# A change to a kernel

A Trainium2 kernel in raw Bass. Each change is traced through the code before it is run; then its result is given, and at the end why.

## The inputs

From the reference program:

~~~python
kernel_name = 'mk_gnn_resnorm_d2_gnn_r8_156d92'
~~~

The reference program's inputs, by name, type and shape:

~~~text
x: float32 [6250, 128]
src: int32 [106250]
dst: int32 [106250]
L0_gnn_W_in: float32 [128, 256]
L0_gnn_b_in: float32 [256]
L0_gnn_router_W: float32 [3, 512, 8]
L0_gnn_router_b: float32 [3, 8]
L0_gnn_weak_W: float32 [3, 4, 256, 256]
L0_gnn_weak_b: float32 [3, 4, 256]
L0_gnn_strong_W1: float32 [3, 4, 256, 512]
L0_gnn_strong_b1: float32 [3, 4, 512]
L0_gnn_strong_W2: float32 [3, 4, 512, 256]
L0_gnn_strong_b2: float32 [3, 4, 256]
L0_gnn_conf_W: float32 [3, 256, 1]
L0_gnn_conf_b: float32 [3, 1]
L0_gnn_W_out: float32 [256, 128]
L0_gnn_b_out: float32 [128]
L1_gnn_W1: float32 [128, 128]
L1_gnn_a_src1: float32 [4, 32]
L1_gnn_a_dst1: float32 [4, 32]
L1_gnn_b1: float32 [128]
L1_gnn_W2: float32 [128, 128]
L1_gnn_a_src2: float32 [1, 128]
L1_gnn_a_dst2: float32 [1, 128]
L1_gnn_b2: float32 [128]
~~~

## The kernel

This version passes the check below. Parts that the changes do not touch are left out, as marked.

~~~python
import concourse.bass as bass
from concourse import mybir
from contextlib import ExitStack
F32 = mybir.dt.float32
BF16 = mybir.dt.bfloat16
I32 = mybir.dt.int32
U32 = mybir.dt.uint32
ALU = mybir.AluOpType
ACT = mybir.ActivationFunctionType
AX = mybir.AxisListType
P = 128
N = 6250
E = 106250
GROUPS = -(-N // P)
NP = GROUPS * P
ET = 832
EP = ET * P
DUMMY = NP
IN, H, LAYERS = 128, 256, 3
LOOPS = 3750
NW, NS = 4, 4
NE = NW + NS
HEADS, HID = 4, 32
HC = HID + 1
GW = HEADS * HC + HEADS
SLOTS = 4
RING = 32
UNITS = RING // SLOTS
RUN = 64
COLS = GROUPS * RUN + RUN
UMAX = (E + GROUPS * 2 * SLOTS + RING) // SLOTS
CAP = UMAX * SLOTS + RUN
STRIDE = 22
HIST = 8
LOWEST = -1.5e38
DUMMY_SCORE = -1.0e38
EPS_LN = 1e-5
EPS_GAT = 1e-16
def w(eng, sem, value):
    if not (isinstance(value, int) and value <= 0):
        eng.wait_ge(sem, value)
def gnn_kernel(nc, x, src, dst, W_in, b_in, router_W, router_b, weak_W, weak_b, strong_W1, strong_b1,
               strong_W2, strong_b2, conf_W, conf_b, W_out, b_out, W1, a_src1, a_dst1, b1, W2, a_src2,
               a_dst2, b2, out):
    ctx = ExitStack()
    with ctx:
        def sb(name, shape, dt=F32):
            return ctx.enter_context(nc.sbuf_tensor(name, shape, dt))
        def sem(name):
            return ctx.enter_context(nc.semaphore(name))
        def dram(name, shape, dt=F32):
            return nc.dram_tensor(name, shape, dt, kind="Internal").ap()
# ... lines 53 to 56 left out
        PART_ROWS = (0, 32, 64)
        h_res = sb("h_res", [P, GROUPS, H])
        x_res = sb("x_res", [P, GROUPS, IN])
# ... lines 60 to 68 left out
        run_raw = wbuf[:, 0:GROUPS * RUN].bitcast(I32).rearrange("p (g k) -> p g k", k=RUN)
        slots_sb = wbuf[:, GROUPS * RUN:GROUPS * RUN + COLS].bitcast(I32)
# ... lines 71 to 109 left out
        cum_at = sb("cum_at", [1, GROUPS + 2], I32)
# ... lines 111 to 135 left out
        part = sb("part", [P, H])
        strong = [sb(f"strong{i}", [P, NS, 4, P]) for i in range(2)]
        weak = sb("weak", [P, NW, H])
        room = [t[:].rearrange("p s c n -> p (s c n)") for t in strong]
# ... lines 140 to 145 left out
        logit = sb("logit", [P, NE + 1])
        top = sb("top", [P, 8])
        top_at = sb("top_at", [P, 8], U32)
        top_f = sb("top_f", [P, 2])
        ex_in = sb("ex_in", [P, 2])
        ex = sb("ex", [P, 2])
        gate_n = sb("gate_n", [P, 4])
        gate_ab = sb("gate_ab", [P, 2, NE])
        gates = sb("gates", [P, NE])
        gates_t = [sb(f"gates_t{i}", [NE, P]) for i in range(2)]
        x1 = [sb(f"x1_{i}", [P, IN]) for i in range(2)]
        x1_t = [sb(f"x1_t{i}", [P, IN]) for i in range(2)]
        ln_st = sb("ln_st", [P, 6])
        ln_of = sb("ln_of", [P, 2])
        ln_mv = sb("ln_mv", [P, GROUPS, 2])
        ln_r = sb("ln_r", [P, 3, GROUPS])
        ad_cur = sb("ad_cur", [P, HEADS])
        score = sb("score", [P, SLOTS + 1, HEADS])
        m_new = sb("m_new", [P, HEADS])
        shifted = sb("shifted", [P, SLOTS + 1, HEADS])
        gacc = sb("gacc", [P, HEADS, HC])
        rden = sb("rden", [P, HEADS])
        def bank(name):
            return ctx.enter_context(nc.psum_tensor(name, [P, 512], F32))
        ps_w1 = [bank("ps_w1a"), bank("ps_w1b")]
        ps_weak = [bank("ps_weak_a"), bank("ps_weak_b")]
        ps_gate = bank("ps_gate")
        ps_moe = bank("ps_moe")
        ps_tr = bank("ps_tr")
        ps_sum = bank("ps_sum")
        acc = ps_sum[:, 0:H]
        s_const, s_ints, s_par, s_xin, s_dummy, s_wts = (sem(n) for n in (
            "s_const", "s_ints", "s_par", "s_xin", "s_dummy", "s_wts"))
        s_keys, s_1h, s_1h_used, s_hist, s_tot, s_pre, s_off, s_offT = (sem(n) for n in (
            "s_keys", "s_1h", "s_1h_used", "s_hist", "s_tot", "s_pre", "s_off", "s_offT"))
        s_bkt, s_bsum, s_bscan, s_below, s_base, s_own, s_rank, s_meta, s_scat, s_perm = (sem(n) for n in (
            "s_bkt", "s_bsum", "s_bscan", "s_below", "s_base", "s_own", "s_rank", "s_meta", "s_scat", "s_perm"))
        s_runs, s_hperm, s_xperm, s_degp, s_degT, s_kmax, s_cumP, s_cum, s_slots, s_slotst, s_long, s_longrun, s_longst = (sem(n) for n in (
            "s_runs", "s_hperm", "s_xperm", "s_degp", "s_degT", "s_kmax", "s_cumP", "s_cum", "s_slots",
            "s_slotst", "s_long", "s_longrun", "s_longst"))
        s_xc, s_xT, s_xTs, s_h0, s_h0s, s_h0st, s_prep, s_prepP = (sem(n) for n in (
            "s_xc", "s_xT", "s_xTs", "s_h0", "s_h0s", "s_h0st", "s_prep", "s_prepP"))
        gathered = [sem(f"gathered{u}") for u in range(UNITS)]
        staged = [sem(f"staged{h}") for h in range(2)]
        half_begun, arrived, round_gathered, ring_free, table_done = (sem(n) for n in (
            "half_begun", "arrived", "round_gathered", "ring_free", "table_done"))
        hcur_ready, agg_ready, opT_ready, opT_copied = sem("hcur_ready"), sem("agg_ready"), sem("opT_ready"), sem("opT_copied")
        logits_ready, logits_copied, top_ready, exp_ready, gates_ready = (sem(n) for n in (
            "logits_ready", "logits_copied", "top_ready", "exp_ready", "gates_ready"))
        w1_ready, relu_ready, gated, w2_ready = sem("w1_ready"), sem("relu_ready"), sem("gated"), sem("w2_ready")
        weak_ready, weak_copied, weak_added = sem("weak_ready"), sem("weak_copied"), sem("weak_added")
        bcast_ready, gatesT_ready, gatesT_copied, h_done = sem("bcast_ready"), sem("gatesT_ready"), sem("gatesT_copied"), sem("h_done")
        hout_ready, houtT_ready, houtT_copied, b_out_ready, z_ready, var_ready, rstd_ready = (sem(n) for n in (
            "hout_ready", "houtT_ready", "houtT_copied", "b_out_ready", "z_ready", "var_ready", "rstd_ready"))
        x1_ready, x1T_ready, x1T_copied, ones_set, row_ready, row_done = (sem(n) for n in (
            "x1_ready", "x1T_ready", "x1T_copied", "ones_set", "row_ready", "row_done"))
        shift_ready, p_ready, neg_ready, nexp_ready, z_done = (sem(n) for n in (
            "shift_ready", "p_ready", "neg_ready", "nexp_ready", "z_done"))
        s_out = sem("s_out")
        block = ctx.enter_context(nc.Block())
        n_par = [0]
        def units_of(eng, g):
            return (eng.value_load(cum[0:1, bass.ds(g, 1)], min_val=0, max_val=UMAX),
                    eng.value_load(cum[0:1, bass.ds(g + 1, 1)], min_val=2, max_val=UMAX))
        def all_units(eng):
            return eng.value_load(cum[0:1, GROUPS:GROUPS + 1], min_val=UNITS, max_val=UMAX)
        WT_DMAS = 2 * 2 + 4 + 1
        PAR_DMAS = 5 + 3 + 4 * LAYERS + 2 * (2 + 2 * HEADS)
        @block.sync
        def _(sp):
            sp.dma_start(dst_i[:], dst.rearrange("(p t) -> p t", p=P)).then_inc(s_ints, 16)
            sp.dma_start(x_res[:], x.rearrange("(g p) n -> p g n", p=P)).then_inc(s_xin, 16)
            sp.wait_ge(s_prep, 1)
            def par(o, i):
                sp.dma_start(o, i).then_inc(s_par, 16)
                n_par[0] += 1
# ... lines 222 to 255 left out
            sp.dma_start(perm[:], meta_tab.rearrange("(p g) c -> p g c", p=P)).then_inc(s_perm, 16)
            sp.wait_ge(s_slots, 1)
            sp.dma_start(slot_tab[:, 0:COLS], slots_sb).then_inc(s_slotst, 16)
            sp.wait_ge(s_long, 1)
            total = all_units(sp)
            bodies = total // UNITS
# ... lines 262 to 286 left out
        def _(pool):
# ... lines 288 to 328 left out
            for g in range(GROUPS):
                pool.indirect_dma_start(out=run_raw[:, g, :], out_offset=None, in_=src.rearrange("(a e) -> a e", a=1),
                                        in_offset=bass.IndirectOffsetOnAxis(ap=perm[:, g, 1:2], axis=1))\
                    .then_inc(gathered[UNITS - 1] if g < SLOTS else s_runs, 16)
            pool.wait_ge(s_h0st, 16 * GROUPS)
            for g in range(GROUPS):
                pool.indirect_dma_start(out=h_res[:, g, :], out_offset=None, in_=hidden_tab[0],
                                        in_offset=bass.IndirectOffsetOnAxis(ap=perm[:, g, 0:1], axis=0)).then_inc(s_hperm, 16)
            pool.wait_ge(s_slotst, 16)
            pool.wait_ge(s_cum, 1)
            most = pool.value_load(cum[0:1, GROUPS + 1:GROUPS + 2], min_val=1, max_val=E)
            with pool.If(most > RUN // SLOTS):
                with pool.Fori(0, GROUPS) as g:
# ... lines 342 to 345 left out
                    with pool.Fori(c0, c1) as c:
# ... lines 347 to 351 left out
                        pool.indirect_dma_start(out=long_raw[:], out_offset=None, in_=src.rearrange("(a e) -> a e", a=1),
                                                in_offset=bass.IndirectOffsetOnAxis(ap=long_idx[:, 0:1], axis=1)).then_inc(s_longrun, 16)
                        pool.wait_ge(s_longrun, c * 16 + 16)
                        nc.gpsimd.tensor_tensor(long_raw[:], long_raw[:], long_dummy[:], ALU.subtract)
                        pool.drain()
# ... lines 357 to 362 left out
                        pool.drain()
                        pool.dma_start(slot_tab[:, bass.ds(c * SLOTS, SLOTS)], long_raw[:]).then_inc(s_longst, 16)
                        nc.gpsimd.tensor_scalar(long_off[:, 0:1], long_off[:, 0:1], float(SLOTS), None, ALU.add)
                        nc.gpsimd.tensor_scalar(long_off[:, 1:2], long_off[:, 1:2], float(-SLOTS), None, ALU.add)
                        pool.wait_ge(s_longst, c * 16 + 16)
            pool.drain().then_inc(s_long, 1)
            pool.wait_ge(s_dummy, 16 * (LAYERS + 4))
            total = all_units(pool)
            bodies = total // UNITS
            for r in range(LAYERS + 2):
# ... lines 373 to 389 left out
                if r == LAYERS - 1:
                    for g in range(GROUPS):
                        pool.indirect_dma_start(out=x_res[:, g, :], out_offset=None, in_=x,
                                                in_offset=bass.IndirectOffsetOnAxis(ap=perm[:, g, 0:1], axis=0)).then_inc(s_xperm, 16)
                for g in range(GROUPS):
                    ids = bass.IndirectOffsetOnAxis(ap=perm[:, g, 0:1], axis=0)
                    if r < LAYERS - 1:
                        pool.wait_ge(h_done, r * GROUPS + g + 1)
                        pool.indirect_dma_start(out=hidden_tab[r + 1], out_offset=ids, in_=h_res[:, g, :], in_offset=None)\
                            .then_inc(table_done, 16)
# ... lines 400 to 410 left out
        def _(dve):
# ... lines 412 to 490 left out
            nc.vector.tensor_copy(deg_p[:], perm[:, :, 2])
            dve.drain().then_inc(s_degp, 1)
            nc.vector.tensor_copy(loop_cap[:], perm[:, :, 0])
            dve.drain()
# ... lines 495 to 499 left out
            nc.vector.reciprocal(rdeg[:], rdeg[:])
            dve.wait_ge(s_degT, 1)
            nc.vector.tensor_reduce(kmax[:], ps_tr[0:GROUPS, 256:384], AX.X, ALU.max)
            dve.drain()
# ... lines 504 to 507 left out
            nc.vector.tensor_copy(kmax[:], kmax_i[:])
            dve.drain().then_inc(s_kmax, 1)
            dve.wait_ge(s_cumP, 1)
            nc.vector.tensor_copy(cum_f[:, 0:GROUPS + 1], ps_sum[0:1, 128:128 + GROUPS + 1])
            nc.vector.tensor_reduce(cum_f[:, GROUPS + 1:GROUPS + 2], ps_sum[0:1, 256:256 + GROUPS], AX.X, ALU.max)
            dve.drain()
            nc.vector.tensor_copy(cum[:], cum_f[:])
            nc.vector.tensor_scalar(cum_at[:], cum_f[:], float(SLOTS), float(COLS - RUN), ALU.mult, ALU.min)
            dve.drain()
            nc.vector.tensor_scalar(cum[:, GROUPS:GROUPS + 1], cum_f[:, GROUPS:GROUPS + 1], float(UNITS - 1), None, ALU.add)
            dve.drain()
            nc.vector.tensor_scalar(cum[:, GROUPS:GROUPS + 1], cum[:, GROUPS:GROUPS + 1], UNITS.bit_length() - 1,
                                    UNITS.bit_length() - 1, ALU.logical_shift_right, ALU.logical_shift_left)
            dve.drain().then_inc(s_cum, 1)
            dve.wait_ge(s_h0s, GROUPS)
            nc.vector.tensor_tensor(run_m.rearrange("p (g k) -> p g k", k=RUN), iota[:, 0:RUN].unsqueeze(1).to_broadcast([P, GROUPS, RUN]),
                                    deg_p[:].unsqueeze(2).to_broadcast([P, GROUPS, RUN]), ALU.is_lt)
            dve.wait_ge(gathered[UNITS - 1], 16 * SLOTS)
            dve.wait_ge(s_runs, 16 * (GROUPS - SLOTS))
            nc.vector.tensor_scalar(run_f, run_raw.rearrange("p g k -> p (g k)"), float(-DUMMY), None, ALU.add)
            dve.drain()
            nc.vector.tensor_tensor(run_f, run_f, run_m, ALU.mult)
            dve.drain()
            nc.vector.tensor_scalar(run_raw.rearrange("p g k -> p (g k)"), run_f, float(DUMMY), None, ALU.add)
            with dve.Fori(0, GROUPS) as g:
                at = dve.value_load(cum_at[0:1, bass.ds(g, 1)], min_val=0, max_val=COLS - RUN)
                dve.drain()
                nc.vector.tensor_copy(slots_sb[:, bass.ds(at, RUN)], run_raw[:, bass.ds(g, 1), :].rearrange("p a k -> p (a k)"))
            dve.drain().then_inc(s_slots, 1)
            total = all_units(dve)
            def aggregate(r, g):
                n = g + r * GROUPS
                c0, c1 = units_of(dve, g)
                dve.drain()
                nc.vector.memset(acc, 0.0)
                with dve.Fori(total * r + c0, total * r + c1) as q:
                    dve.drain()
                    dve.wait_ge(arrived, q + (r + 2))
                    nc.vector.tensor_reduce(part[:], ring[:, bass.ds((q % UNITS) * SLOTS, SLOTS), :].rearrange("p s n -> p n s"),
                                            AX.X, ALU.add).then_inc(ring_free, 1)
                    dve.drain()
                    nc.vector.tensor_tensor(acc, acc, part[:], ALU.add)
                dve.drain()
                w(dve, opT_ready, n)
                nc.vector.tensor_scalar(agg[:], acc, rdeg[:, bass.ds(g, 1)], None, ALU.mult).then_inc(agg_ready, 1)
            def gate_experts(r, g, odd):
                n = g + r * GROUPS
                dve.wait_ge(bcast_ready, n + 1)
                for s in range(NS):
                    dve.wait_ge(relu_ready, n * NS + (s + 1))
                    nc.vector.tensor_tensor(strong[odd][:, s, :, :], strong[odd][:, s, :, :],
                                            ps_gate[:, s * P:(s + 1) * P].unsqueeze(1).to_broadcast([P, 4, P]), ALU.mult).then_inc(gated, 1)
                dve.wait_ge(weak_copied, n + 1)
                nc.vector.tensor_reduce(part[:], weak[:].rearrange("p e n -> p n e"), AX.X, ALU.add).then_inc(weak_added, 1)
                dve.drain()
                hg = h_res[:, bass.ds(g, 1), :].rearrange("p a n -> p (a n)")
                nc.vector.tensor_tensor(hg, hg, part[:], ALU.add)
            def add_strong(r, g):
                dve.drain()
                dve.wait_ge(w2_ready, g + (r * GROUPS + 1))
                hg = h_res[:, bass.ds(g, 1), :].rearrange("p a n -> p (a n)")
                nc.vector.tensor_tensor(hg, hg, ps_moe[:, 0:H], ALU.add).then_inc(h_done, 1)
            def choose(r, g):
                n = g + r * GROUPS
                dve.wait_ge(logits_copied, n + 1)
                nc.vector.tensor_scalar(ex_in[:, 1:2], logit[:, NE:NE + 1], -1.0, None, ALU.mult)
                nc.vector.max(top[:], logit[:, 0:NE])
                dve.drain()
                nc.vector.max_index(top_at[:], top[:], logit[:, 0:NE])
                nc.vector.tensor_tensor(ex_in[:, 0:1], top[:, 1:2], top[:, 0:1], ALU.subtract)
                dve.drain().then_inc(top_ready, 1)
                nc.vector.tensor_copy(top_f[:], top_at[:, 0:2])
                dve.drain()
                dve.wait_ge(exp_ready, n + 1)
                nc.vector.tensor_scalar(gate_n[:, 0:2], ex[:], 1.0, None, ALU.add)
                dve.drain()
                nc.vector.reciprocal(gate_n[:, 0:2], gate_n[:, 0:2])
                dve.drain()
                nc.vector.tensor_tensor(gate_n[:, 2:3], gate_n[:, 0:1], gate_n[:, 1:2], ALU.mult)
                dve.drain()
                nc.vector.tensor_tensor(gate_n[:, 3:4], gate_n[:, 2:3], ex[:, 0:1], ALU.mult)
                dve.drain()
                for k in range(2):
                    nc.vector.tensor_scalar(gate_ab[:, k, :], iota[:, 0:NE], top_f[:, k:k + 1], gate_n[:, 2 + k:3 + k], ALU.is_equal, ALU.mult)
                dve.drain()
                nc.vector.tensor_tensor(gates[:], gate_ab[:, 0, :], gate_ab[:, 1, :], ALU.add).then_inc(gates_ready, 1)
            dve.wait_ge(s_hperm, 16 * GROUPS)
            for r in range(LAYERS):
                def step(g, odd):
                    aggregate(r, g)
                    add_strong(r, g - 3)
                    gate_experts(r, g - 2, odd)
                    choose(r, g - 1)
                aggregate(r, 0)
                aggregate(r, 1)
                choose(r, 0)
                aggregate(r, 2)
                gate_experts(r, 0, 0)
                choose(r, 1)
                with dve.Fori(0, (GROUPS - 3) // 2) as i:
                    step(i * 2 + 3, 1)
                    step(i * 2 + 4, 0)
                add_strong(r, GROUPS - 3)
                gate_experts(r, GROUPS - 2, 1)
                choose(r, GROUPS - 1)
                gate_experts(r, GROUPS - 1, 0)
                add_strong(r, GROUPS - 2)
                add_strong(r, GROUPS - 1)
            def moments(g):
                dve.drain()
                nc.vector.bn_stats(ln_st[:], x_res[:, bass.ds(g, 1), :].rearrange("p a n -> p (a n)"))
                dve.drain()
                nc.vector.bn_aggr(ln_of[:], ln_st[:])
                dve.drain()
                nc.vector.tensor_copy(ln_mv[:, bass.ds(g, 1), :].rearrange("p a n -> p (a n)"), ln_of[:])
            def all_rstd(count):
                dve.drain()
                nc.vector.tensor_scalar(ln_r[:, 0, :], ln_mv[:, :, 1], EPS_LN, None, ALU.add).then_inc(var_ready, 1)
                dve.wait_ge(rstd_ready, count)
            nc.vector.memset(gat_rows, 1.0).then_inc(ones_set, 1)
            dve.wait_ge(s_xperm, 16 * GROUPS)
            def residual(g, odd):
                xg = x_res[:, bass.ds(g, 1), :].rearrange("p a n -> p (a n)")
                dve.wait_ge(b_out_ready, g + 1)
                nc.vector.tensor_tensor(xg, ps_weak[odd][:, 0:IN], xg, ALU.add).then_inc(z_ready, 1)
                moments(g)
            with dve.Fori(0, GROUPS // 2) as i:
                residual(i * 2, 0)
                residual(i * 2 + 1, 1)
            residual(GROUPS - 1, 0)
            all_rstd(1)
            def normalize(g, odd):
                xg = x_res[:, bass.ds(g, 1), :].rearrange("p a n -> p (a n)")
                return nc.vector.tensor_scalar(xg, xg, ln_mv[:, bass.ds(g, 1), 0:1].rearrange("p a n -> p (a n)"),
                                               ln_r[:, 2, bass.ds(g, 1)], ALU.subtract, ALU.mult)
            def x1_row(g, odd, before):
                if before:
                    dve.wait_ge(x1T_ready, g - 1)
                normalize(g, odd)
                dve.drain()
                nc.vector.tensor_copy(x1[odd][:], x_res[:, bass.ds(g, 1), :].rearrange("p a n -> p (a n)")).then_inc(x1_ready, 1)
            x1_row(0, 0, False)
            x1_row(1, 1, False)
            with dve.Fori(1, GROUPS // 2) as i:
                x1_row(i * 2, 0, True)
                x1_row(i * 2 + 1, 1, True)
            x1_row(GROUPS - 1, 0, True)
            for k in range(2):
                r = LAYERS + k
                def rows_of(unit):
                    return ring[:, bass.ds(unit % UNITS * SLOTS, SLOTS), 0:GW]
                def score_unit(q):
                    dve.wait_ge(arrived, total * LAYERS + q + (r + 2))
                    nc.vector.tensor_tensor(score[:, 0:SLOTS, :], rows_of(q)[:, :, GW - HEADS:GW],
                                            ad_cur[:].unsqueeze(1).to_broadcast([P, SLOTS, HEADS]), ALU.add)
                def leaky():
                    nc.vector.scalar_tensor_tensor(score[:, 0:SLOTS, :], score[:, 0:SLOTS, :], 0.2, score[:, 0:SLOTS, :], ALU.mult, ALU.max)
                def highest():
                    nc.vector.tensor_reduce(m_new[:], score[:].rearrange("p s h -> p h s"), AX.X, ALU.max)
                def shift():
                    nc.vector.tensor_tensor(shifted[:], score[:], m_new[:].unsqueeze(1).to_broadcast([P, SLOTS + 1, HEADS]), ALU.subtract)
                    dve.drain().then_inc(shift_ready, 1)
                    nc.vector.tensor_copy(score[:, SLOTS, :], m_new[:])
                def weigh(count, unit):
                    p = ps_gate[:, 0:(SLOTS + 1) * HEADS].rearrange("p (s h) -> p s h", h=HEADS)
                    dve.wait_ge(p_ready, count)
                    nc.vector.tensor_tensor(terms[:, SLOTS, :, :], gacc[:], p[:, SLOTS, :].unsqueeze(2).to_broadcast([P, HEADS, HC]), ALU.mult)
                    nc.vector.tensor_tensor(terms[:, 0:SLOTS, :, :], rows_of(unit)[:, :, 0:HEADS * HC].rearrange("p s (h c) -> p s h c", c=HC),
                                            p[:, 0:SLOTS, :].unsqueeze(3).to_broadcast([P, SLOTS, HEADS, HC]), ALU.mult).then_inc(ring_free, 1)
                def add_up():
                    nc.vector.tensor_reduce(gacc[:].rearrange("p h c -> p (h c)"), terms[:].rearrange("p s h c -> p (h c) s"), AX.X, ALU.add)
# ... lines 679 to 745 left out
            all_rstd(2)
            with dve.Fori(0, GROUPS) as g:
                normalize(g, 0).then_inc(z_done, 1)
        @block.scalar
        def _(act):
            act.wait_ge(s_prepP, 1)
            nc.scalar.activation(b1_t[:], ps_weak[0][:, 0:LAYERS * NS * 4], ACT.Copy)
            act.drain().then_inc(s_prepP, 1)
            for k in range(2):
                act.wait_ge(s_prepP, 3 + 4 * k)
                nc.scalar.activation(gat_wt[:], ps_weak[0][:, 128:256], ACT.Copy)
                act.drain().then_inc(s_prepP, 1)
                act.wait_ge(s_prepP, 5 + 4 * k)
                nc.scalar.activation(gat_w[k][:, P:P + 2 * HEADS], ps_weak[1][:, 0:2 * HEADS], ACT.Copy)
                act.drain().then_inc(s_prepP, 1)
            act.wait_ge(s_xin, 16)
            with act.Fori(0, GROUPS) as g:
                nc.scalar.activation(x1[0][:], x_res[:, bass.ds(g, 1), :].rearrange("p a n -> p (a n)"), ACT.Copy).then_inc(s_xc, 1)
                act.wait_ge(s_xT, g + 1)
                nc.scalar.activation(x1_t[0][:], ps_w1[0][:, 0:P], ACT.Copy).then_inc(s_xTs, 1)
                act.wait_ge(s_h0, g + 1)
                nc.scalar.activation(h_res[:, bass.ds(g, 1), :].rearrange("p a n -> p (a n)"), ps_w1[1][:, 0:H], ACT.Copy).then_inc(s_h0s, 1)
            def operands(r, g, odd):
                n = g + r * GROUPS
                if r == 0:
                    act.wait_ge(s_hperm, 16 * GROUPS)
                else:
                    act.wait_ge(h_done, g + ((r - 1) * GROUPS + 1))
                w(act, opT_ready, n)
                nc.scalar.activation(h_cur[0][:], h_res[:, bass.ds(g, 1), :].rearrange("p a n -> p (a n)"), ACT.Copy).then_inc(hcur_ready, 1)
                act.wait_ge(opT_ready, n + 1)
                w(act, logits_ready, n)
                nc.scalar.activation(h_t[0][:], ps_tr[:, 0:H], ACT.Copy)
                w(act, weak_ready, n - 1)
                nc.scalar.activation(agg_t[odd][:], ps_tr[:, H:2 * H], ACT.Copy).then_inc(opT_copied, 1)
            def logits(r, g):
                act.wait_ge(logits_ready, g + (r * GROUPS + 1))
                nc.scalar.activation(logit[:], ps_moe[:, H:H + NE + 1], ACT.Copy).then_inc(logits_copied, 1)
            def gate_exp(r, g):
                act.wait_ge(top_ready, g + (r * GROUPS + 1))
                nc.scalar.activation(ex[:], ex_in[:], ACT.Exp).then_inc(exp_ready, 1)
            def relu(r, g, odd, experts):
                n = g + r * GROUPS
                w(act, w2_ready, n - 1)
                for s in experts:
                    act.wait_ge(w1_ready, n * NS + (s + 1))
                    for c in range(4):
                        j = (r * NS + s) * 4 + c
                        last = nc.scalar.activation(strong[odd][:, s, c, :], ps_w1[s % 2][:, c * P:(c + 1) * P], ACT.Relu, bias=b1_t[:, j:j + 1])
                    last.then_inc(relu_ready, 1)
            def weak_relu(r, g, odd):
                n = g + r * GROUPS
                act.wait_ge(gatesT_ready, n + 1)
                w(act, w2_ready, n - 1)
                nc.scalar.activation(gates_t[odd][:], ps_moe[0:NE, 384:512], ACT.Copy).then_inc(gatesT_copied, 1)
                act.wait_ge(weak_ready, n + 1)
                act.wait_ge(gates_ready, n + 1)
                w(act, weak_added, n)
                for e in range(NW):
                    last = nc.scalar.activation(weak[:, e, :], ps_weak[e // 2][:, (e % 2) * H:(e % 2 + 1) * H], ACT.Relu, scale=gates[:, e:e + 1])
                last.then_inc(weak_copied, 1)
            for r in range(LAYERS):
                def step(g, odd):
                    operands(r, g, odd)
                    relu(r, g - 1, 1 - odd, (0, 1))
                    gate_exp(r, g - 1)
                    logits(r, g)
                    relu(r, g - 1, 1 - odd, (2, 3))
                    weak_relu(r, g - 1, 1 - odd)
                operands(r, 0, 0)
                logits(r, 0)
                relu(r, 0, 0, range(NS))
                operands(r, 1, 1)
                gate_exp(r, 0)
                logits(r, 1)
                weak_relu(r, 0, 0)
                step(2, 0)
                with act.Fori(0, (GROUPS - 3) // 2) as i:
                    step(i * 2 + 3, 1)
                    step(i * 2 + 4, 0)
                gate_exp(r, GROUPS - 1)
                relu(r, GROUPS - 1, 0, range(NS))
                weak_relu(r, GROUPS - 1, 0)
            def state(g, odd, before):
                act.wait_ge(h_done, g + (LAYERS - 1) * GROUPS + 1)
                if before:
                    act.wait_ge(houtT_ready, g - 1)
                nc.scalar.activation(h_cur[odd][:], h_res[:, bass.ds(g, 1), :].rearrange("p a n -> p (a n)"), ACT.Copy).then_inc(hout_ready, 1)
            def state_t(g, odd):
                act.wait_ge(houtT_ready, g + 1)
                nc.scalar.activation(h_t[odd][:], ps_w1[odd][:, 0:H], ACT.Copy).then_inc(houtT_copied, 1)
            state(0, 0, False)
            state(1, 1, False)
            state_t(0, 0)
            with act.Fori(1, GROUPS // 2) as i:
                state(i * 2, 0, True)
                state_t(i * 2 - 1, 1)
# ... lines 843 to 846 left out
            state_t(GROUPS - 1, 0)
            def all_rstd(count):
                act.wait_ge(var_ready, count)
                nc.scalar.activation(ln_r[:, 1, :], ln_r[:, 0, :], ACT.Ln)
                act.drain()
                nc.scalar.activation(ln_r[:, 2, :], ln_r[:, 1, :], ACT.Exp, scale=-0.5).then_inc(rstd_ready, 1)
            all_rstd(1)
            def table_operand(k, g, odd):
                act.wait_ge(x1T_ready, g + (k * GROUPS + 1))
                nc.scalar.activation(x1_t[odd][:], ps_w1[odd][:, 0:P], ACT.Copy).then_inc(x1T_copied, 1)
            def table_row(k, g, odd):
                act.wait_ge(row_ready, g + (k * GROUPS + 1))
                row = gat_rows[:, bass.ds(g, 1), :].rearrange("p a n -> p (a n)")
                nc.scalar.activation(row[:, 0:HEADS * HC].rearrange("p (h c) -> p h c", c=HC)[:, :, 0:HID],
                                     ps_weak[odd][:, 0:P].rearrange("p (h c) -> p h c", c=HID), ACT.Copy)
                nc.scalar.activation(row[:, GW - HEADS:GW], ps_weak[odd][:, P:P + HEADS], ACT.Copy)
                nc.scalar.activation(ad[k][:, bass.ds(g, 1), :].rearrange("p a n -> p (a n)"), ps_weak[odd][:, P + HEADS:P + 2 * HEADS], ACT.Copy)
                act.drain().then_inc(row_done, 1)
# ... lines 865 to 873 left out
            def weights(k, g):
                c0, c1 = units_of(act, g)
                with act.Fori(total * k + c0, total * k + c1) as q:
                    act.wait_ge(shift_ready, q + 1)
                    nc.scalar.activation(ps_gate[:, 0:(SLOTS + 1) * HEADS], shifted[:].rearrange("p s h -> p (s h)"), ACT.Exp).then_inc(p_ready, 1)
            def elu_exp(g):
                act.wait_ge(neg_ready, g + 1)
                nc.scalar.activation(y_exp[:], y_neg[:], ACT.Exp).then_inc(nexp_ready, 1)
# ... lines 882 to 899 left out
        def _(pe):
            mm = nc.tensor.matmul
            pe.wait_ge(s_const, 1)
            pe.wait_ge(s_par, 16 * PAR_DMAS)
            nc.tensor.transpose(ps_weak[0][:, 0:LAYERS * NS * 4], b1_rows[:], ident[0:LAYERS * NS * 4, 0:LAYERS * NS * 4]).then_inc(s_prepP, 1)
            for k in range(2):
                pe.wait_ge(s_prepP, 2 + 4 * k)
                nc.tensor.transpose(ps_weak[0][:, 128:256], gat_w[k][:, 0:P], ident[:]).then_inc(s_prepP, 1)
                pe.wait_ge(s_prepP, 4 + 4 * k)
                mm(ps_weak[1][:, 0:2 * HEADS], gat_wt[:], gat_a[k][:], start=True, stop=True).then_inc(s_prepP, 1)
            pe.wait_ge(s_prepP, 10)
            def count(i, half):
                pe.wait_ge(s_1h, i * 2 + (half + 1))
                for t in range(HIST):
                    last = mm(ps_sum[0:GROUPS, 0:P], hi1h[:, half, t, :], lo1h[:, half, t, :], start=False, stop=False)
                last.then_inc(s_1h_used, 1)
# ... lines 916 to 941 left out
            for g in range(GROUPS):
# ... lines 943 to 945 left out
                mm(own, tri_b[:], bucket1h[:, g, :], start=False, stop=True).then_inc(s_own, 1)
            pe.wait_ge(s_degp, 1)
            nc.tensor.transpose(ps_tr[0:GROUPS, 256:384], deg_p[:], ident[:]).then_inc(s_degT, 1)
            pe.wait_ge(s_kmax, 1)
            mm(ps_sum[0:1, 128:128 + GROUPS + 1], kmax[:], tri[0:GROUPS, 0:GROUPS + 1], start=True, stop=True)
            nc.tensor.transpose(ps_sum[0:1, 256:256 + GROUPS], kmax[:], ident[0:GROUPS, 0:GROUPS]).then_inc(s_cumP, 1)
            def operands(r, g):
                n = g + r * GROUPS
                pe.wait_ge(hcur_ready, n + 1)
                w(pe, opT_copied, n)
                nc.tensor.transpose(ps_tr[:, 0:P], h_cur[0][:, 0:P], ident[:])
                nc.tensor.transpose(ps_tr[:, P:H], h_cur[0][:, P:H], ident[:])
                pe.wait_ge(agg_ready, n + 1)
                nc.tensor.transpose(ps_tr[:, H:H + P], agg[:, 0:P], ident[:])
                nc.tensor.transpose(ps_tr[:, H + P:2 * H], agg[:, P:H], ident[:]).then_inc(opT_ready, 1)
            def router(r, g, odd):
                n = g + r * GROUPS
                w(pe, h_done, n - 2)
                w(pe, gatesT_copied, n - 1)
                pe.wait_ge(opT_copied, n + 1)
                lg = ps_moe[:, H:H + NE + 1]
                mm(lg, ones_row[:], rt_b[:, r, :], start=True, stop=False)
                for k in range(2):
                    mm(lg, h_t[0][:, k * P:(k + 1) * P], rt_w[:, r, k, :], start=False, stop=False)
                for k in range(2):
                    last = mm(lg, agg_t[odd][:, k * P:(k + 1) * P], rt_w[:, r, 2 + k, :], start=False, stop=k == 1)
                last.then_inc(logits_ready, 1)
            def strong_first(r, g, odd, experts):
                n = g + r * GROUPS
                for s in experts:
                    w(pe, relu_ready, n * NS + (s - 1))
                    for c in range(4):
                        for k in range(2):
                            last = mm(ps_w1[s % 2][:, c * P:(c + 1) * P], w1_w[:, k, s, c * P:(c + 1) * P],
                                      agg_t[odd][:, k * P:(k + 1) * P], start=k == 0, stop=k == 1)
                    last.then_inc(w1_ready, 1)
            def gates_transposed(r, g, more):
                n = g + r * GROUPS
                pe.wait_ge(gates_ready, n + 1)
                if more:
                    pe.wait_ge(logits_copied, n + 2)
                nc.tensor.transpose(ps_moe[0:NE, 384:512], gates[:], ident[:]).then_inc(gatesT_ready, 1)
            def weak_experts(r, g, odd):
                n = g + r * GROUPS
                w(pe, weak_copied, n)
                for j in range(2):
                    mm(ps_weak[j][:], ones_b[:], wk_parts[:, r, j * 512:(j + 1) * 512], start=True, stop=False)
                    for k in range(2):
                        last = mm(ps_weak[j][:], agg_t[odd][:, k * P:(k + 1) * P], wk_w[:, k, j * 512:(j + 1) * 512], start=False, stop=k == 1)
                last.then_inc(weak_ready, 1)
            def broadcast(r, g):
                n = g + r * GROUPS
                w(pe, gated, n * NS)
                for s in range(NS):
                    last = mm(ps_gate[:, s * P:(s + 1) * P], gates[:, NW + s:NW + s + 1].to_broadcast([P, P]), ident[:], start=True, stop=True)
                last.then_inc(bcast_ready, 1)
            def second(r, g, odd, more):
                n = g + r * GROUPS
                pe.wait_ge(gatesT_copied, n + (2 if more else 1))
                w(pe, h_done, n)
                mm(ps_moe[:, 0:H], gates_t[odd][:], b2_w[:], start=True, stop=False)
                for s in range(NS):
                    pe.wait_ge(gated, n * NS + (s + 1))
                    for c in range(4):
                        last = mm(ps_moe[:, 0:H], strong[odd][:, s, c, :], w2_w[:, c, s, :], start=False, stop=s == NS - 1 and c == 3)
                last.then_inc(w2_ready, 1)
            for r in range(LAYERS):
                def step(g, odd):
                    operands(r, g)
                    strong_first(r, g - 1, 1 - odd, (0, 1))
                    router(r, g, odd)
                    strong_first(r, g - 1, 1 - odd, (2, 3))
                    gates_transposed(r, g - 1, True)
                    weak_experts(r, g - 1, 1 - odd)
                    second(r, g - 2, odd, True)
                    broadcast(r, g - 1)
                pe.wait_ge(s_wts, 16 * WT_DMAS * (r + 1))
                operands(r, 0)
                router(r, 0, 0)
                strong_first(r, 0, 0, range(NS))
                weak_experts(r, 0, 0)
                operands(r, 1)
                router(r, 1, 1)
                gates_transposed(r, 0, True)
                broadcast(r, 0)
                step(2, 0)
                with pe.Fori(0, (GROUPS - 3) // 2) as i:
                    step(i * 2 + 3, 1)
                    step(i * 2 + 4, 0)
                strong_first(r, GROUPS - 1, 0, range(NS))
                gates_transposed(r, GROUPS - 1, False)
                weak_experts(r, GROUPS - 1, 0)
                broadcast(r, GROUPS - 1)
                second(r, GROUPS - 2, 1, True)
                second(r, GROUPS - 1, 0, False)
            def state_t(g, odd, before):
                pe.wait_ge(hout_ready, g + 1)
                if before:
                    pe.wait_ge(houtT_copied, g - 1)
                nc.tensor.transpose(ps_w1[odd][:, 0:P], h_cur[odd][:, 0:P], ident[:])
                nc.tensor.transpose(ps_w1[odd][:, P:H], h_cur[odd][:, P:H], ident[:]).then_inc(houtT_ready, 1)
            def project(g, odd, before):
                if before:
                    pe.wait_ge(z_ready, g - 1)
                mm(ps_weak[odd][:, 0:IN], ones_row[:], b_out_r[:], start=True, stop=False)
                pe.wait_ge(houtT_copied, g + 1)
                for k in range(2):
                    last = mm(ps_weak[odd][:, 0:IN], h_t[odd][:, k * P:(k + 1) * P], w_out[:, k, :], start=False, stop=k == 1)
                last.then_inc(b_out_ready, 1)
            state_t(0, 0, False)
            state_t(1, 1, False)
            project(0, 0, False)
            state_t(2, 0, True)
            project(1, 1, False)
            with pe.Fori(1, GROUPS // 2) as i:
                state_t(i * 2 + 1, 1, True)
                project(i * 2, 0, True)
# ... lines 1063 to 1065 left out
            def table_operand(k, g, odd, before):
                n = g + k * GROUPS
                pe.wait_ge(x1_ready, n + 1)
                if before:
                    pe.wait_ge(x1T_copied, n + 1 - before)
                nc.tensor.transpose(ps_w1[odd][:, 0:P], x1[odd][:], ident[:]).then_inc(x1T_ready, 1)
            def table_row(k, g, odd, before):
                n = g + k * GROUPS
                pe.wait_ge(x1T_copied, n + 1)
                if before:
                    pe.wait_ge(row_done, n + 1 - before)
                mm(ps_weak[odd][:, 0:P + 2 * HEADS], x1_t[odd][:], gat_w[k][:], start=True, stop=True).then_inc(row_ready, 1)
            pe.wait_ge(z_ready, GROUPS)
            table_operand(0, 0, 0, 0)
            table_operand(0, 1, 1, 0)
# ... lines 1081 to 1092 left out
_INS = ['x', 'src', 'dst', 'L0_gnn_W_in', 'L0_gnn_b_in', 'L0_gnn_router_W', 'L0_gnn_router_b', 'L0_gnn_weak_W', 'L0_gnn_weak_b',
# ... lines 1094 to 1096 left out
def kernel(**inputs):
# ... lines 1098 to 1102 left out
    for name in _INS:
# ... lines 1104 to 1111 left out
        args.append(nc.dram_tensor(f"in_{name}", a.shape, mybir.dt.from_np(a.dtype), kind="ExternalInput").ap())
    args.append(nc.dram_tensor("out", (NP, IN), F32, kind="ExternalOutput").ap())
# ... lines 1114 to 1117 left out
~~~

## The check

Each version is built for the chip and then run in the instruction-level simulator with its race detector on. The run must end, and the outputs must be finite and agree with the reference within bounds. A version can fail by a data race, a semaphore race, a deadlock, NaN or inf, wrong values, a read of memory that it has not written, or a refusal by the build. The simulator fills memory that was never written with NaN and refuses most reads of bytes that still belong to an earlier tile. The race detector takes semaphore waits and drains, with what follows from them, as order. Queue order serves between TensorE's matmuls and transposes, except in the row-tile case below; on another engine it does not order a compute instruction's write after an earlier compute instruction's read, whatever the distance. It also counts as data races, when nothing orders them, two engines on one PSUM bank and 32-partition quadrant, reads included; two matmuls from different row tiles of one tiling mode into one bank and quadrant; and two Pool instructions in which different Q7 cores both read or both write the same 16 partitions, the cores being counted from each operand's start partition. A wait on an engine's compute instruction covers its earlier compute instructions. Most reads of SBUF or PSUM bytes last written under another tensor's name are refused, padding included.

## Change 1, to the kernel above

~~~diff
--- before.py
+++ after.py
@@ -155,8 +155,8 @@
         gates_t = [sb(f"gates_t{i}", [NE, P]) for i in range(2)]
         x1 = [sb(f"x1_{i}", [P, IN]) for i in range(2)]
         x1_t = [sb(f"x1_t{i}", [P, IN]) for i in range(2)]
-        ln_st = sb("ln_st", [P, 6])
-        ln_of = sb("ln_of", [P, 2])
+        ln_st = sb("ln_st", [P, 2, 6])
+        ln_of = sb("ln_of", [P, 2, 2])
         ln_mv = sb("ln_mv", [P, GROUPS, 2])
         ln_r = sb("ln_r", [P, 3, GROUPS])
         ad_cur = sb("ad_cur", [P, HEADS])
@@ -180,8 +180,8 @@
             "s_keys", "s_1h", "s_1h_used", "s_hist", "s_tot", "s_pre", "s_off", "s_offT"))
         s_bkt, s_bsum, s_bscan, s_below, s_base, s_own, s_rank, s_meta, s_scat, s_perm = (sem(n) for n in (
             "s_bkt", "s_bsum", "s_bscan", "s_below", "s_base", "s_own", "s_rank", "s_meta", "s_scat", "s_perm"))
-        s_runs, s_hperm, s_xperm, s_degp, s_degT, s_kmax, s_cumP, s_cum, s_slots, s_slotst, s_long, s_longrun, s_longst = (sem(n) for n in (
-            "s_runs", "s_hperm", "s_xperm", "s_degp", "s_degT", "s_kmax", "s_cumP", "s_cum", "s_slots",
+        s_runs, s_hperm, s_xperm, s_degp, s_degT, s_kmax, s_cumP, s_cum, s_compact, s_slots, s_slotst, s_long, s_longrun, s_longst = (sem(n) for n in (
+            "s_runs", "s_hperm", "s_xperm", "s_degp", "s_degT", "s_kmax", "s_cumP", "s_cum", "s_compact", "s_slots",
             "s_slotst", "s_long", "s_longrun", "s_longst"))
         s_xc, s_xT, s_xTs, s_h0, s_h0s, s_h0st, s_prep, s_prepP = (sem(n) for n in (
             "s_xc", "s_xT", "s_xTs", "s_h0", "s_h0s", "s_h0st", "s_prep", "s_prepP"))
@@ -529,10 +529,15 @@
             nc.vector.tensor_tensor(run_f, run_f, run_m, ALU.mult)
             dve.drain()
             nc.vector.tensor_scalar(run_raw.rearrange("p g k -> p (g k)"), run_f, float(DUMMY), None, ALU.add)
-            with dve.Fori(0, GROUPS) as g:
+            dve.drain().then_inc(s_compact, 1)
+            def compact(g):
                 at = dve.value_load(cum_at[0:1, bass.ds(g, 1)], min_val=0, max_val=COLS - RUN)
-                dve.drain()
-                nc.vector.tensor_copy(slots_sb[:, bass.ds(at, RUN)], run_raw[:, bass.ds(g, 1), :].rearrange("p a k -> p (a k)"))
+                dve.wait_ge(s_compact, g + 1)
+                nc.vector.tensor_scalar(slots_sb[:, bass.ds(at, RUN)], run_raw[:, bass.ds(g, 1), :].rearrange("p a k -> p (a k)"),
+                                        0.0, None, ALU.add).then_inc(s_compact, 1)
+            with dve.Fori(0, GROUPS // 2) as i:
+                compact(i * 2)
+            compact(GROUPS - 1)
             dve.drain().then_inc(s_slots, 1)
             total = all_units(dve)
             def aggregate(r, g):
@@ -595,9 +600,9 @@
             for r in range(LAYERS):
                 def step(g, odd):
                     aggregate(r, g)
-                    add_strong(r, g - 3)
                     gate_experts(r, g - 2, odd)
                     choose(r, g - 1)
+                    add_strong(r, g - 3)
                 aggregate(r, 0)
                 aggregate(r, 1)
                 choose(r, 0)
@@ -607,34 +612,41 @@
                 with dve.Fori(0, (GROUPS - 3) // 2) as i:
                     step(i * 2 + 3, 1)
                     step(i * 2 + 4, 0)
-                add_strong(r, GROUPS - 3)
                 gate_experts(r, GROUPS - 2, 1)
                 choose(r, GROUPS - 1)
+                add_strong(r, GROUPS - 3)
                 gate_experts(r, GROUPS - 1, 0)
                 add_strong(r, GROUPS - 2)
                 add_strong(r, GROUPS - 1)
             def moments(g):
                 dve.drain()
-                nc.vector.bn_stats(ln_st[:], x_res[:, bass.ds(g, 1), :].rearrange("p a n -> p (a n)"))
-                dve.drain()
-                nc.vector.bn_aggr(ln_of[:], ln_st[:])
-                dve.drain()
-                nc.vector.tensor_copy(ln_mv[:, bass.ds(g, 1), :].rearrange("p a n -> p (a n)"), ln_of[:])
+                nc.vector.bn_stats(ln_st[:, 0, :], x_res[:, bass.ds(g, 1), :].rearrange("p a n -> p (a n)"))
+                dve.drain()
+                nc.vector.bn_aggr(ln_of[:, 0, :], ln_st[:, 0, :])
+                dve.drain()
+                nc.vector.tensor_copy(ln_mv[:, bass.ds(g, 1), :].rearrange("p a n -> p (a n)"), ln_of[:, 0, :])
             def all_rstd(count):
                 dve.drain()
                 nc.vector.tensor_scalar(ln_r[:, 0, :], ln_mv[:, :, 1], EPS_LN, None, ALU.add).then_inc(var_ready, 1)
                 dve.wait_ge(rstd_ready, count)
             nc.vector.memset(gat_rows, 1.0).then_inc(ones_set, 1)
             dve.wait_ge(s_xperm, 16 * GROUPS)
-            def residual(g, odd):
-                xg = x_res[:, bass.ds(g, 1), :].rearrange("p a n -> p (a n)")
-                dve.wait_ge(b_out_ready, g + 1)
-                nc.vector.tensor_tensor(xg, ps_weak[odd][:, 0:IN], xg, ALU.add).then_inc(z_ready, 1)
-                moments(g)
+            def residual(g, count):
+                for k in range(count):
+                    dve.wait_ge(b_out_ready, g + (k + 1))
+                    xg = x_res[:, bass.ds(g + k, 1), :].rearrange("p a n -> p (a n)")
+                    nc.vector.tensor_tensor(xg, ps_weak[k][:, 0:IN], xg, ALU.add).then_inc(z_ready, 1)
+                dve.drain()
+                for k in range(count):
+                    nc.vector.bn_stats(ln_st[:, k, :], x_res[:, bass.ds(g + k, 1), :].rearrange("p a n -> p (a n)"))
+                dve.drain()
+                for k in range(count):
+                    nc.vector.bn_aggr(ln_of[:, k, :], ln_st[:, k, :])
+                dve.drain()
+                nc.vector.tensor_copy(ln_mv[:, bass.ds(g, count), :], ln_of[:, 0:count, :])
             with dve.Fori(0, GROUPS // 2) as i:
-                residual(i * 2, 0)
-                residual(i * 2 + 1, 1)
-            residual(GROUPS - 1, 0)
+                residual(i * 2, 2)
+            residual(GROUPS - 1, 1)
             all_rstd(1)
             def normalize(g, odd):
                 xg = x_res[:, bass.ds(g, 1), :].rearrange("p a n -> p (a n)")
@@ -765,6 +777,12 @@
                 nc.scalar.activation(x1_t[0][:], ps_w1[0][:, 0:P], ACT.Copy).then_inc(s_xTs, 1)
                 act.wait_ge(s_h0, g + 1)
                 nc.scalar.activation(h_res[:, bass.ds(g, 1), :].rearrange("p a n -> p (a n)"), ps_w1[1][:, 0:H], ACT.Copy).then_inc(s_h0s, 1)
+            act.wait_ge(s_cum, 1)
+            with act.Fori(0, GROUPS // 2) as i:
+                at = act.value_load(cum_at[0:1, bass.ds(i * 2 + 1, 1)], min_val=0, max_val=COLS - RUN)
+                act.wait_ge(s_compact, i * 2 + 2)
+                nc.scalar.activation(slots_sb[:, bass.ds(at, RUN)], run_raw[:, bass.ds(i * 2 + 1, 1), :].rearrange("p a k -> p (a k)"),
+                                     ACT.Copy).then_inc(s_compact, 1)
             def operands(r, g, odd):
                 n = g + r * GROUPS
                 if r == 0:
@@ -809,8 +827,8 @@
                     operands(r, g, odd)
                     relu(r, g - 1, 1 - odd, (0, 1))
                     gate_exp(r, g - 1)
+                    relu(r, g - 1, 1 - odd, (2, 3))
                     logits(r, g)
-                    relu(r, g - 1, 1 - odd, (2, 3))
                     weak_relu(r, g - 1, 1 - odd)
                 operands(r, 0, 0)
                 logits(r, 0)
@@ -819,7 +837,11 @@
                 gate_exp(r, 0)
                 logits(r, 1)
                 weak_relu(r, 0, 0)
-                step(2, 0)
+                relu(r, 1, 1, range(NS))
+                operands(r, 2, 0)
+                gate_exp(r, 1)
+                logits(r, 2)
+                weak_relu(r, 1, 1)
                 with act.Fori(0, (GROUPS - 3) // 2) as i:
                     step(i * 2 + 3, 1)
                     step(i * 2 + 4, 0)
@@ -981,9 +1003,10 @@
                     last.then_inc(w1_ready, 1)
             def gates_transposed(r, g, more):
                 n = g + r * GROUPS
-                pe.wait_ge(gates_ready, n + 1)
                 if more:
                     pe.wait_ge(logits_copied, n + 2)
+                else:
+                    pe.wait_ge(h_done, n - 1)
                 nc.tensor.transpose(ps_moe[0:NE, 384:512], gates[:], ident[:]).then_inc(gatesT_ready, 1)
             def weak_experts(r, g, odd):
                 n = g + r * GROUPS
@@ -995,6 +1018,7 @@
                 last.then_inc(weak_ready, 1)
             def broadcast(r, g):
                 n = g + r * GROUPS
+                pe.wait_ge(gates_ready, n + 1)
                 w(pe, gated, n * NS)
                 for s in range(NS):
                     last = mm(ps_gate[:, s * P:(s + 1) * P], gates[:, NW + s:NW + s + 1].to_broadcast([P, P]), ident[:], start=True, stop=True)
@@ -1012,13 +1036,12 @@
             for r in range(LAYERS):
                 def step(g, odd):
                     operands(r, g)
-                    strong_first(r, g - 1, 1 - odd, (0, 1))
+                    strong_first(r, g - 1, 1 - odd, range(NS))
                     router(r, g, odd)
-                    strong_first(r, g - 1, 1 - odd, (2, 3))
+                    broadcast(r, g - 1)
                     gates_transposed(r, g - 1, True)
                     weak_experts(r, g - 1, 1 - odd)
                     second(r, g - 2, odd, True)
-                    broadcast(r, g - 1)
                 pe.wait_ge(s_wts, 16 * WT_DMAS * (r + 1))
                 operands(r, 0)
                 router(r, 0, 0)
@@ -1026,16 +1049,22 @@
                 weak_experts(r, 0, 0)
                 operands(r, 1)
                 router(r, 1, 1)
+                broadcast(r, 0)
                 gates_transposed(r, 0, True)
-                broadcast(r, 0)
-                step(2, 0)
+                strong_first(r, 1, 1, range(NS))
+                operands(r, 2)
+                router(r, 2, 0)
+                broadcast(r, 1)
+                gates_transposed(r, 1, True)
+                weak_experts(r, 1, 1)
+                second(r, 0, 0, True)
                 with pe.Fori(0, (GROUPS - 3) // 2) as i:
                     step(i * 2 + 3, 1)
                     step(i * 2 + 4, 0)
                 strong_first(r, GROUPS - 1, 0, range(NS))
+                broadcast(r, GROUPS - 1)
                 gates_transposed(r, GROUPS - 1, False)
                 weak_experts(r, GROUPS - 1, 0)
-                broadcast(r, GROUPS - 1)
                 second(r, GROUPS - 2, 1, True)
                 second(r, GROUPS - 1, 0, False)
             def state_t(g, odd, before):
~~~

### Trace

1. Hunks in order.
- `ln_st` becomes [P,2,6] and `ln_of` [P,2,2].
- Semaphore `s_compact` is added.
- The DVE copy loop into `slots_sb` is split: even g on DVE, odd g on ACT.
- DVE `add_strong(g-3)` moves behind `choose(g-1)`, in `step` and in the tail.
- `moments` indexes slot 0, and `residual` handles `count` groups at once.
- ACT gains the odd copy loop, `relu(2,3)` precedes `logits`, and `step(2,0)` is written out in another order.
- PE: `gates_transposed` loses its `gates_ready` wait and gains `h_done` in the tail. `broadcast` gains `gates_ready` and moves earlier. All four `strong_first` parts precede `router`, and the head is written out.

2. Space. `ln_st` and `ln_of` grow by 32 bytes per partition together; the total cannot be formed. The printed semaphores number about 100 with the new one, and the Trainium skill's overview gives 256.

3. Compaction counts. GROUPS = 49. The drain brings `s_compact` to 1. DVE g=0 waits 1 and makes 2; ACT g=1 waits 2 and makes 3; DVE g=2 waits 3 and makes 4. Middle: DVE g=24 waits 25, ACT g=25 waits 26. Last: DVE g=46 waits 47, ACT g=47 waits 48 and makes 49, and `compact(48)` waits 49. Could two increments meet one wait? Each increment sits behind a wait for the previous value, so only one is possible at a time.

4. Overlap in `slots_sb`. Each group writes 64 columns and the next overwrites the surplus, so ascending order is essential. The chain gives it across engines, and it replaces the removed `dve.drain()`. SP reads after `s_slots`: the DVE drain follows the wait for 49, which covers the ACT write of g=47 and the earlier ones. ACT reads of `run_raw` follow value 2, hence the drain that gave 1.

5. ACT operands. `cum_at` is written by DVE and drained before `s_cum`; ACT waits `s_cum` before `value_load`. The bounds equal DVE's. The copy is int32 to int32 in SBUF through fp32. Values are at most DUMMY = 6272, which fp32 holds exactly, and `+ 0.0` on DVE is exact too. Could ACT block here? It has already issued all `s_h0s` increments, which DVE awaits, and the printed path to `s_cum` (`s_kmax`, `s_cumP`) needs nothing later from ACT. Closed.

6. Head, r=0, followed through all engines.
- PE does operands(0), router(0), strong_first(0), weak(0), operands(1), router(1).
- DVE choose(0) gets its exp from ACT `gate_exp(0)`, which follows operands(1). PE broadcast(0) then has `gates_ready` 1, and transposed(0) waits `logits_copied` 2, from logits(1).
- ACT weak_relu(0) finishes, then relu(1). PE strong_first(1): s=2 waits `relu_ready` 5, which ACT produces before operands(2).
- PE operands(2) needs `agg_ready` 3; DVE aggregate(2) follows choose(0).
- DVE gate_experts(0) has `bcast_ready` 1, `relu_ready` 4 and `weak_copied` 1, then choose(1) meets `gate_exp(1)`.
- ACT logits(2) gives 3, so transposed(1) proceeds; second(0) needs `gatesT_copied` 2 from weak_relu(1). No cycle.

7. Step g=3. Router(3) waits `h_done` 1, which DVE now gives only after choose(2). Does choose(2) depend on router(3)? It needs `logits_copied` 3 (old) and `exp_ready` 3 from `gate_exp(2)`. That sits after ACT relu(2,(0,1)), whose `w2_ready` 1 came from second(0). PE strong_first(2) runs before router(3), with s=2 and s=3 needing only relu 0 and 1. Then ACT relu(2,3) consumes `w1_ready` before logits(3). Closed; g=25 differs only by constants.

8. Last step and tail. Step 48: router waits `h_done` 46, from add_strong(45), which needs `w2_ready` 46 of second(45) in step 47. Tail: broadcast(48) waits `gates_ready` 49 and `gated` 192. Transposed(48) waits `h_done` 47, from add_strong(46), needing `w2_ready` 47 of second(46), already issued. gate_experts(48) is behind add_strong(46), so no inversion arises. Second(47) waits `gatesT_copied` 49 and `h_done` 47; second(48) waits 48.

9. Bank `ps_moe`, where even two readers collide. Second(g-3) writes; DVE reads in add_strong(g-3); router(g) waits `h_done` n-2, exactly that read; ACT logits(g) waits router; transposed waits `logits_copied`; ACT copies `gates_t`; second(g-2) waits that copy. In the tail no router separates add_strong(46) from transposed(48). `gates_ready` no longer implies the read, since add_strong now follows choose. The new line `pe.wait_ge(h_done, n - 1)` = 47 closes it. Logits of 48 were read before choose(48), thus before `gates_ready` 49.

10. Is `gates` read early? Transposed has no `gates_ready` wait, but broadcast with that wait precedes it at all four sites (two in the head, step, tail). Is it overwritten early? `bcast_ready` no longer covers the transpose. DVE choose(g-1) follows gate_experts(g-2), which waits `weak_copied`; ACT issues that only after waiting `gatesT_ready`. That covers the transpose, and its own `scale=gates` reads.

11. Other buffers. `ps_gate`: broadcast(g-1) waits `gated` for all of g-2. `agg_t`: ACT operands(g) waits `weak_ready` n-1, and strong_first(g-2) and router(g-2) precede that matmul on PE. `logit`: ACT logits(g) follows `gate_exp(g-1)`, whose `top_ready` is on a drain after the DVE reads. `strong[1]` in the head at r=1: relu(1) waits `w2_ready` 49.

12. Drains lost by moving add_strong: gate_experts writes `part` after aggregate read it, but aggregate drains after its loop. In the tail, choose(48) and add_strong(46) drain before `part` is rewritten. `h_res` updates of one group have drains between them.

13. Residual. i=0: waits `b_out_ready` 1 and 2 and reads `ps_weak[0]` and `[1]`, matching project's parity. PE project(2) waits `z_ready` 1, project(3) waits 2; neither holds back the pair awaited. The last, g=48 with count 1, reads bank 0 at 49. bn_stats, bn_aggr and the copy are each separated by drains, and the previous copy's reads of `ln_of` are drained before the next bn_aggr. Slots 0:count of `ln_of` are written first. The two ps_weak additions act on different `x_res` groups.

14. SP's weight reloads lie in the left-out lines, so which semaphores they await against the reordered PE work cannot be checked. In the printed PE code, second(48) remains the layer's last matmul group.

15. Weighing: every traced chain closes. The riskiest new access is transposed(48) into `ps_moe` beside DVE's read of second(46), closed by the `h_done` wait; next is the cross-engine overlapping write of `slots_sb`, closed by the `s_compact` chain. Remaining doubt rests on unprinted weight-load waits and the builder's view of the int32 ACT copy. The forecast is a pass.

Verdict before the run: it passes the check (chance of passing: 86 in 100).

### Result

The version passed the check.

## Why change 1 passed

A near version failed with a data race:

~~~text
PsumBankConflict: PSUM bank conflict (core 0): PE WRITE(ps_moe) and the earlier DVE READ(ps_moe) both use PSUM bank 5, partitions 0-31, and nothing orders them: the earlier instruction is DVE instruction #1914 and engine PE is only synchronized with DVE instructions through #1913.
Prior Instruction I-3779 : DVE TensorTensor wait:S[w2_ready]>=47 out=[dt.float32@h_res_set+11776:[[12544, 128], [1, 256]]] in=[dt.float32@h_res_set+11776:[[12544, 128], [1, 256]], dt.float32@ps_moe_set:[[512, 128], [1, 256]]] op=AluOpType.add  update:S[h_done]++1
[cut]
~~~

From that version to this one:

~~~diff
--- before.py
+++ after.py
@@ -1006,4 +1006,6 @@
                 if more:
                     pe.wait_ge(logits_copied, n + 2)
+                else:
+                    pe.wait_ge(h_done, n - 1)
                 nc.tensor.transpose(ps_moe[0:NE, 384:512], gates[:], ident[:]).then_inc(gatesT_ready, 1)
             def weak_experts(r, g, odd):
~~~

The easiest place to break is the layer tail. `add_strong(r, GROUPS - 3)` now follows `choose(r, GROUPS - 1)`, so DVE reads `ps_moe[:, 0:H]` for group 46 after it has produced `gates`. PE then transposes `gates` into `ps_moe[0:NE, 384:512]`, the same bank and partitions 0-31.

In the original kernel, `add_strong` preceded `choose`, so PE's wait on `gates_ready` 49 covered the read. Now that wait, moved into `broadcast`, does not. No router call, with its `h_done` wait, lies in between.

The near version lacks only the `else` branch. Its message names this read: `w2_ready` at least 47 is group 46 in the first layer, and offset 11776 is 46 × 256. With n = 48, `pe.wait_ge(h_done, n - 1)` waits for 47, the increment on exactly that addition. In the next layer n = 97 gives 96 = 49 + 47.

The wait cannot lock: the read needs `w2_ready` 47 from `second(46)`, which PE issued in its last loop step. In the loop, `logits_copied` leads back through the router to its `h_done` wait.

The deciding rule, that two engines on one PSUM bank and quadrant need order even at disjoint columns, is in the message and in the Trainium skill's PSUM page, which reports a hardware collision error. The chip was not run.

The trace in hindsight. The forecast was right. Step 9 decided it: it saw that `gates_ready` no longer implies DVE's read of `ps_moe` and named the `h_done` wait for 47; step 8 showed that the wait can be met. Step 14 rested on left-out weight-reload lines, and step 15 left the int32 ACT copy to the builder. The pass settles both for the build and the simulator: the copy was accepted with right values, and the reloads raced with nothing. Neither is settled for the chip.

To carry over. When a PSUM read is moved behind the instruction whose semaphore used to cover it, look at every later access to that bank by another engine, reads included and at other columns too, and find a wait that now covers the read; check the loop's tail separately, where the waits of the steady step are missing.
